# A change to a kernel

A Trainium2 kernel in raw Bass. Each change is traced through the code before it is run; then its result is given, and at the end why.

## The inputs

From the reference program:

~~~python
kernel_name = 'mk_xattn_ffn_d1_seqx_r4_db7af0'
~~~

The reference program's inputs, by name, type and shape:

~~~text
x: float32 [8, 256, 256]
ctx_1024: float32 [8, 77, 256]
itok_BxS_0_1023: int32 [8, 256]
itok_BxS2_0_2047: int32 [8, 77]
L0_xattn_q1_w: float32 [256, 256]
L0_xattn_q2_w: float32 [256, 256]
L0_xattn_kv1_w: float32 [512, 256]
L0_xattn_kv2_w: float32 [512, 256]
L0_xattn_proj_w: float32 [256, 256]
L0_xattn_proj_b: float32 [256]
L0_xattn_norm_w: float32 [256]
L0_xattn_lambda_1: float32 [1, 16, 1, 1]
L0_xattn_lambda_2: float32 [1, 16, 1, 1]
L0_ffn_gate_w: float32 [8, 256]
L0_ffn_gate_up_proj: float32 [8, 2048, 256]
L0_ffn_down_proj: float32 [8, 256, 1024]
~~~

## The kernel

This version passes the check below. Parts that the changes do not touch are left out, as marked.

~~~python
from contextlib import ExitStack
import numpy as np
import concourse.bass as bass
from concourse import mybir
F32 = mybir.dt.float32
BF16 = mybir.dt.bfloat16
F16 = mybir.dt.float16
I32 = mybir.dt.int32
U32 = mybir.dt.uint32
ALU = mybir.AluOpType
ACT = mybir.ActivationFunctionType
AX = mybir.AxisListType
P = 128
B, S, D = 8, 256, 256
SK = 77
H, HD = 16, 16
E, FF = 8, 1024
T = B * S
TT = T // P
TPB = S // P
KC = D // P
# ... lines 22 to 25 left out
NTP = NS * SUB
CANDS = (288, 304, 320, 352, 384, 448, CAP)
# ... lines 28 to 33 stand in the diff
NCH = (W1N + W2N) // CH
EARLY = 4
STG = 2
ATT = [*range(EARLY * NCH), E * NCH - 2, E * NCH - 1]
LATE = [(n, half * CH // 2) for n in range(EARLY * NCH, E * NCH - 2) for half in range(2)]
# ... lines 39 to 46 left out
def moe_attention_kernel(nc, x, ctxT, wqT, wkT, wvT, projT, proj_b, norm_w, lam1, lam2, gateT, w1, w2, out):
    ctx = ExitStack()
    with ctx:
        def sb(name, shape, dt):
            return ctx.enter_context(nc.sbuf_tensor(name, shape, dt))
        def sem(name):
            return ctx.enter_context(nc.semaphore(name))
# ... lines 54 to 74 left out
        setup = carver(tail, EW)
        qst = [big(H * S, BF16).rearrange("p (h q) -> p h q", h=H) for _ in range(2)]
        kst = [big(H * 2 * SK, BF16).rearrange("p (h n) -> p h n", h=H) for _ in range(2)]
        VWP = H * VW + 16
        vp = big(B * VWP).rearrange("p (b n) -> p b n", b=B)
        wq_sb = big(KC * 2 * D).rearrange("p (k n) -> p k n", k=KC)
        bias_bc = big(D)
        gate_sb = big(KC * E).rearrange("p (k n) -> p k n", k=KC)
        bn = big(TPB * 2 * 6).rearrange("p (w t n) -> p w t n", w=2, t=TPB)
        mv = big(TPB * 2 * 2).rearrange("p (w t n) -> p w t n", w=2, t=TPB)
        veps = big(TPB * 3).rearrange("p (w t) -> p w t", w=3)
        rstd = big(TPB * 3).rearrange("p (w t) -> p w t", w=3)
# ... lines 87 to 91 left out
        pj_sb = big(KC * D).rearrange("p (k n) -> p k n", k=KC)
        ots = big(4 * 512).rearrange("p (g n) -> p g n", g=4)
        xa = big(TPB * D).rearrange("p (t n) -> p t n", t=TPB)
        xd = big(TPB * D).rearrange("p (t n) -> p t n", t=TPB)
        mT = big(S, BF16)
# ... lines 97 to 101 left out
        rc = big(2 * H).rearrange("p (a h) -> p a h", a=2)
        lams = big(3 * H).rearrange("p (a h) -> p a h", a=3)
        normw = big(KC)
        negh = big(2)
        xn = att(TPB * D).rearrange("p (t n) -> p t n", t=TPB)
        xnT = att(KC * S).rearrange("p (k n) -> p k n", k=KC)
        qh = att(4 * S, BF16).rearrange("p (m n) -> p m n", m=4)
# ... lines 109 to 116 stand in the diff
        r_rank = after(TT * E).rearrange("p (t e) -> p t e", t=TT)
        r_iota = after(P)
# ... lines 119 to 159 left out
        hT = [ffb(2 * CAP, BF16).rearrange("p (s n) -> p s n", s=2) for _ in range(3)]
        yT = ffb(KC * CAP).rearrange("p (k n) -> p k n", k=KC)
        y_sb = [ffb(D) for _ in range(2)]
        spare = carver(FB[:, 7680:13312], 5632)
        pr = [tail[:, 2 * W1N + 1024 * n:2 * W1N + 1024 * (n + 1)].bitcast(F32) for n in range(4)] + [spare(512) for _ in range(4)]
        late_stage = [tail[:, 2 * W1N + CH * n:2 * W1N + CH * (n + 1)].bitcast(F32) for n in range(LSTG)]
        stage = [FB[:, 3072 + 2 * CH * n:3072 + 2 * CH * (n + 1)].bitcast(F32) for n in range(STG)]
        logits = FB[:, 7168:7168 + 2 * TT * E].bitcast(F32).rearrange("p (t e) -> p t e", t=TT)
# ... lines 168 to 173 stand in the diff
        def turned_bank(n):
            return turn_bank if n < 2 * NS - 1 else bank[0]
        def y_bank(s, kc):
# ... lines 177 to 183 stand in the diff
        ctx_in = sem("ctx_in")
        kvw_in = sem("kvw_in")
        wq_in = sem("wq_in")
        wv_in = sem("wv_in")
        smalls_in = sem("smalls_in")
        zq_out = sem("zq_out")
        pads_out = sem("pads_out")
# ... lines 191 to 197 stand in the diff
        vp_ready = sem("vp_ready")
        pj_ready = sem("pj_ready")
# ... lines 200 to 205 stand in the diff
        xn_ready = sem("xn_ready")
        xt_mm = sem("xt_mm")
        xnT_ready = sem("xnT_ready")
# ... lines 209 to 216 left out
        mT_ready = sem("mT_ready")
        m_in = sem("m_in")
# ... lines 219 to 231 left out
        xm1_ready = sem("xm1_ready")
# ... lines 233 to 271 left out
        kst_in = [[sem(f"kst_in{p}{half}") for half in range(2)] for p in range(2)]
# ... lines 273 to 299 left out
        DVE_PLAN = (
            ("QL", 1, 2), ("MX", 0, 1), ("MX", 1, 1), ("DV", 0, -1), ("MX", 2, 1), ("MX", 3, 1), ("N2", 1, -2), ("LN", 0, 3), ("MX", 4, 1),
            ("MX", 5, 1), ("DV", 1, -1), ("MX", 6, 1), ("MX", 7, 1), ("P1", 0, -1), ("LC", 0, -2), ("MX", 8, 1), ("MX", 9, 1), ("MX", 10, 1),
            ("P2", 0, -1), ("MX", 11, 1), ("NEG", 0, 1), ("QL", 0, 3), ("XL", 0, -2), ("XL", 1, -2), ("P1", 1, -1), ("N2", 0, -1), ("P2", 1, -1),
            ("LC", 1, -2), ("LS", 0, 4))
        POOL_PLAN = (
            ("L", 9, -1), ("L", 10, -1), ("L", 11, -1), ("L", 0, 0), ("RM", 1, -2), ("L", 1, 0), ("L", 2, 0), ("R2", 0, -2), ("R2", 1, -2),
            ("L", 3, 0), ("RS", 0, 3), ("L", 4, 0), ("L", 5, 0), ("L", 6, 0), ("L", 7, 0), ("RS", 1, 3), ("RM", 0, -1), ("L", 8, 0))
# ... lines 308 to 314 stand in the diff
        PE_END = (("X2", Z), ("DT", Z + 2), ("DT", Z + 3), ("X2", Z + 1), ("LG", Z), ("OT", Z + 2), ("PJ", Z + 2), ("OT", Z + 3), ("LG", Z + 1),
                  ("PJ", Z + 3), ("X2", Z + 2), ("X2", Z + 3), ("LG", Z + 2), ("LG", Z + 3))
# ... lines 317 to 321 left out
                    ("X2", Z + 3): 6, ("LG", Z + 3): 1}
        def bank_no(kind, n):
# ... lines 324 to 330 stand in the diff
                            yield kind, i, b + ahead
                        else:
                            rest.append((kind, TPB * (b + ahead) + i))
# ... lines 334 to 339 stand in the diff
        def score_group(g):
            u, t = g // 2, g % 2
            return t, range(3 * u, min(3 * u + 3, H))
# ... lines 343 to 348 left out
        def parts(n):
            _, o, apart = piece(ATT[n])
# ... lines 351 to 354 left out
        def late_parts(j):
            n, at = LATE[j]
            _, o, apart = piece(n)
# ... lines 358 to 363 left out
            return xg[c % 2].bitcast(F32) if LAST <= c < LAST + 2 else y_sb[c % 2]
# ... lines 365 to 389 stand in the diff
                sp.dma_start(stage[n % STG], piece(ATT[n])[0]).then_inc(stage_in[n % STG], 16)
# ... lines 391 to 395 left out
            def load_late(j):
                n, at = LATE[j]
                if j < LSTG:
                    sp.wait_ge(pv_mm, H * B)
# ... lines 400 to 406 left out
            def stack_out(dst, r, parts, a, done):
                rows = dst[a, r * HD:(r + 1) * HD].rearrange("d (j half) n -> j d (half n)", half=2)
                src = parts[:, 2 * a:2 * a + 2, :].rearrange("p m n -> p (m n)")
                sp.dma_start(rows, src).then_inc(done, 16)
            def queries_out(b, a):
                if b >= 2:
                    for half in range(2):
                        sp.wait_ge(qst_in[b % 2][half], 32 * (b // 2))
                sp.wait_ge(qh_ready, 2 * b + a + 1)
                stack_out(qd[b % 2], 0, qh, a, qd_out)
                stack_out(qd[b % 2], 1, qh, a, qd_out)
# ... lines 418 to 436 stand in the diff
            def shifts(b):
# ... lines 438 to 483 stand in the diff
                if kind == "QOL":
                    queries_lo_out(b, i)
                if kind == "XA":
                    load_x(b)
# ... lines 488 to 495 stand in the diff
                    sp.dma_start(out[r:r + P, :], xmid[:, i, :]).then_inc(xm_out[i], 16)
                if kind == "XD" and b == B - 1:
# ... lines 498 to 502 left out
                if kind == "W" and piece_of(b, i) is not None and piece_of(b, i) >= SPLIT_FIRST + STG:
# ... lines 504 to 529 left out
        def _(pool):
            pool_count = [0]
            def step(ins, n=pool_count):
                ins.then_inc(pool_step, 1)
                n[0] += 1
                pool.wait_ge(pool_step, n[0])
# ... lines 536 to 539 left out
            def lo_part(n, quarter):
                hi, lo = parts(n)
                c = slice(quarter * CH // 4, (quarter + 1) * CH // 4)
                pool.wait_ge(w_hi, n + 1)
# ... lines 544 to 550 stand in the diff
                nc.gpsimd.iota(r_tok, [[P, TT]], base=1, channel_multiplier=1, allow_small_or_imprecise_dtypes=True).then_inc(rconst_ready, 1)
# ... lines 552 to 559 left out
            def add_epsilon(w, t, src, src_sem, k, mul, eps, done):
                pool.wait_ge(src_sem, k + 1)
                nc.gpsimd.tensor_scalar(veps[:, w, t:t + 1], src, mul, eps, ALU.mult, ALU.add).then_inc(done, 1)
            def inverse_root(w, t, src_sem, k, done):
                pool.wait_ge(src_sem, k + 1)
                nc.gpsimd.tensor_tensor(rstd[:, w, t:t + 1], veps[:, w, t:t + 1], negh[:, 0:1], ALU.pow).then_inc(done, 1)
            def ln1(b):
                for t in range(TPB):
                    add_epsilon(0, t, mv[:, 0, t, 1:2], ln1_stats, TPB * b + t, 1.0, 1e-5, ln1_var)
# ... lines 569 to 580 stand in the diff
                    lo_part(n, quarter)
            routing_constants()
            for kind, i, b in steps(POOL_PLAN):
                if kind == "RS":
                    add_epsilon(0, i, mv[:, 0, i, 1:2], ln1_stats, TPB * b + i, 1.0, 1e-5, ln1_var)
# ... lines 586 to 594 left out
            for i in range(TPB):
                pool.wait_ge(xm_out[i], 16 * B)
                pool.wait_ge(x2_out[i], 16 * B)
# ... lines 598 to 633 left out
        def _(act):
            def hi_part(n):
# ... lines 636 to 642 stand in the diff
                if 2 * b > 0:
                    act.wait_ge(q_mm, 2 * b)
                nc.scalar.activation(xnT.rearrange("p k n -> p (k n)"), A6[:, :], ACT.Copy).then_inc(xnT_ready, 1)
            def q_hi(b, a):
                act.wait_ge(q_mm, 2 * b + a + 1)
                if 96 * b > 0:
                    act.wait_ge(qd_out, 96 * b)
                nc.scalar.activation(qh[:, 2 * a:2 * a + 2, :].rearrange("p m n -> p (m n)"), (A6, A7)[a][:, :], ACT.Copy).then_inc(qh_ready, 1)
            def mt_copy(b):
                act.wait_ge(mt_mm, b + 1)
                if 32 * b > 0:
                    act.wait_ge(m_in, 32 * b)
                nc.scalar.activation(mT[0:64, :], A6[0:64, 0:S // 2].bitcast(BF16), ACT.Copy).then_inc(mT_ready, 1)
            def exp(b, h):
                n = b * H + h
                act.wait_ge(st_mm, n + 1)
                if n >= 8:
                    act.wait_ge(pv_mm, 4 * (n // 4 - 1))
                nc.scalar.activation(pr[n % 8][0:SK, :], st_bank[h % 2][0:SK, :], ACT.Exp).then_inc(p_ready, 1)
            def ots_copy(b, g):
                act.wait_ge(pv_mm, H * b + 4 * g + 4)
                if TPB * b > 0:
                    act.wait_ge(dt_mm, TPB * b)
                nc.scalar.activation(ots[:, g, :], ot_bank[:, :], ACT.Copy).then_inc(ots_ready, 1)
# ... lines 667 to 671 left out
            def oT_copy(n):
# ... lines 673 to 675 left out
                nc.scalar.activation(oT, bank[bank_no("OT", n)][:, 0:KC * P], ACT.Copy).then_inc(oT_ready, 1)
            def x2_hi(b, i):
# ... lines 678 to 680 left out
                nc.scalar.activation(x2s[:, i, 0, :], x2[:, i, :], ACT.Copy).then_inc(x2h_ready, 1)
            def x2T_copy(n):
                act.wait_ge(x2t_mm, n + 1)
                if n == TT - 1:
                    act.wait_ge(pj_mm, TT)
# ... lines 686 to 712 stand in the diff
                    exp(b, i)
                if kind == "OS":
                    ots_copy(b, i)
                if kind == "XC":
                    xnT_copy(b)
                if kind == "QH":
                    q_hi(b, i)
# ... lines 720 to 731 left out
            def xgT_copy(i):
                act.wait_ge(xgt_mm, i + 1)
                nc.scalar.activation(xgT[0][:, :, i * P:(i + 1) * P], first_bank[i][:, 0:2 * P].bitcast(BF16).rearrange("p (c n) -> p c n", c=4),
                                     ACT.Copy).then_inc(xgT_by_act, 1)
# ... lines 736 to 753 left out
            def hidden_hi(k):
# ... lines 755 to 757 left out
                nc.scalar.activation(hT[k % 3][:, 0, :], hid[k % 2], ACT.Copy).then_inc(hi_ready, 1)
            def yT_copy(s, kc):
# ... lines 760 to 762 left out
                nc.scalar.activation(yT[:, kc, :], y_bank(s, kc)[:, :], ACT.Copy).then_inc(yT_ready[kc], 1)
# ... lines 764 to 777 left out
        def _(dve):
            count = [0]
            def step(ins):
# ... lines 781 to 799 stand in the diff
            ln1_stats_of(0)
# ... lines 801 to 819 stand in the diff
                nc.vector.tensor_tensor(ql[:, m, :].rearrange("p m n -> p (m n)"), (A6, A7)[a][:, :], qh[:, m, :].rearrange("p m n -> p (m n)"),
                                        ALU.subtract).then_inc(ql_ready, 1)
            def maxima(b, g):
                t, heads = score_group(g)
                k = len(heads)
                dve.wait_ge(sc_mm, 12 * b + g + 1)
                nc.vector.tensor_reduce(mx[:, t, :, heads[0]:heads[0] + k].rearrange("p a h -> p h a"),
                                        sc_bank[g % 2][:, 0:2 * SK * k].rearrange("p (h a k) -> p h a k", a=2, k=SK), AX.X, ALU.max).then_inc(mx_ready, 1)
            def negate(b):
                dve.wait_ge(mx_ready, 12 * (b + 1))
                if b > 0:
                    dve.wait_ge(mt_mm, b)
                src = mx.rearrange("p t a h -> p (t a) h")
                hi, lo = (mneg.rearrange("p t a s h -> p (t a) s h")[:, :, k, :] for k in range(2))
                step(nc.vector.tensor_scalar(hi, src, -1.0, None, ALU.mult))
                nc.vector.scalar_tensor_tensor(out=lo, in0=src, scalar=-1.0, in1=hi,
# ... lines 836 to 858 stand in the diff
                    ln1_stats_of(b)
                if kind == "LN":
                    ln1_norm(b)
                if kind == "QL":
                    q_lo(b, i)
                if kind == "MX":
                    maxima(b, i)
# ... lines 866 to 880 left out
                if kind == "P1":
# ... lines 882 to 886 left out
                    nc.vector.scalar_tensor_tensor(out=xmid[:, i, :], in0=bank[bank_no("PJ", n)][:, 0:D], scalar=rstd[:, 2, i:i + 1], in1=xd[:, i, :],
                                                   op0=ALU.mult, op1=ALU.add).then_inc(xm1_ready, 1)
                if kind == "P2":
                    dve.wait_ge(xm1_ready, n + 1)
                    nc.vector.tensor_tensor(xmid[:, i, :], xmid[:, i, :], bias_bc, ALU.add).then_inc(xm_ready, 1)
                    dve.wait_ge(xm_ready, n + 1)
                    step(nc.vector.bn_stats(bn[:, 1, i, :], xmid[:, i, :]))
                    nc.vector.bn_aggr(mv[:, 1, i, :], bn[:, 1, i, :]).then_inc(ln2_stats, 1)
                if kind == "N2":
# ... lines 896 to 899 left out
                    nc.vector.tensor_scalar(x2[:, i, :], xmid[:, i, :], mv[:, 1, i, 0:1], rstd[:, 1, i:i + 1],
                                            ALU.subtract, ALU.mult).then_inc(x2_ready, 1)
                if kind == "XL":
                    dve.wait_ge(x2h_ready, n + 1)
# ... lines 904 to 910 stand in the diff
                        nc.vector.tensor_copy(r_cols, r_iota.unsqueeze(2).broadcast_to([P, P, JL]))
                        for c in range(2):
                            g = slice(c * TT // JL, (c + 1) * TT // JL)
                            nc.vector.tensor_copy(r_toks[:, g, :], r_tok.rearrange("p (g j) -> p g j", j=JL))
                    dve.wait_ge(lg_mm, n + 1)
                    nc.vector.tensor_copy(logits[:, n, :], bank[bank_no("LG", n)][:, 0:E]).then_inc(lg_ready, 1)
# ... lines 917 to 921 left out
            for c, m in ((0, r_m1), (1, r_m2)):
                step(nc.vector.tensor_reduce(m, prev, AX.X, ALU.max))
                if c == 1:
                    nc.vector.tensor_tensor(r_diff, r_m2, r_m1, ALU.subtract).then_inc(route_d, 1)
# ... lines 926 to 1062 left out
        def _(pe):
# ... lines 1064 to 1070 left out
            def transposed_x(b):
                pe.wait_ge(xn_ready, TPB * (b + 1))
                A = bank_for(6, xnT_ready, b + 1)
                for k in range(KC):
                    for t in range(TPB):
                        ins = nc.tensor.transpose(A[:, k * S + t * P:k * S + (t + 1) * P], xn[:, t, k * P:(k + 1) * P], identf[:, :])
                ins.then_inc(xt_mm, 1)
            def queries(b, a):
                pe.wait_ge(wq_in, 16 * KC)
                pe.wait_ge(xnT_ready, b + 1)
                A = bank_for(6 + a, ql_ready, 2 * b + a + 1)
                for half in range(2):
                    m = 2 * a + half
                    for k in range(KC):
                        ins = nc.tensor.matmul(A[:, half * S:(half + 1) * S], wq_sb[:, k, m * P:(m + 1) * P], xnT[:, k, :],
                                               start=(k == 0), stop=(k == KC - 1))
                ins.then_inc(q_mm, 1)
            def scores_for_max(b, g):
                t, heads = score_group(g)
                if g == 0:
# ... lines 1091 to 1097 stand in the diff
                    ins = nc.tensor.matmul(sc_bank[g % 2][:, 2 * SK * n:2 * SK * (n + 1)], qst[b % 2][:, h, t * P:(t + 1) * P], kst[b % 2][:, h, :],
                                           start=True, stop=True)
                ins.then_inc(sc_mm, 1)
            def transposed_max(b):
                pe.wait_ge(mneg_ready, b + 1)
                A = bank_for(6, mT_ready, b + 1)
                for t in range(TPB):
                    ins = nc.tensor.transpose(A[0:64, t * 64:(t + 1) * 64].bitcast(BF16), mneg[:, t].rearrange("p a s h -> p (a s h)"), ident[:, :])
                ins.then_inc(mt_mm, 1)
            def scores(b, h):
# ... lines 1108 to 1113 stand in the diff
                    ins = nc.tensor.matmul(st_bank[h % 2][0:SK, a * S:(a + 1) * S], kst[b % 2][:, h, a * SK:(a + 1) * SK], qst[b % 2][:, h, :],
                                           start=True, stop=True)
                ins.then_inc(st_mm, 1)
            def weighted_values(b, g):
                n = 4 * b + g
                if n == 0:
                    pe.wait_ge(v_ready, B)
                    pe.wait_ge(vp_ready, 2)
# ... lines 1122 to 1128 left out
            def heads_to_tokens(n, i):
                pe.wait_ge(ots_ready, 4 * (n // TPB) + 4)
                for a in range(2):
                    A = bank_for((2 if n == TT - 1 else 5) + a, o_ready, n + 1)
                    for g in range(4):
                        c = a * S + i * P
                        ins = nc.tensor.transpose(A[:, g * P:(g + 1) * P], ots[:, g, c:c + P], identf[:, :])
                ins.then_inc(dt_mm, 1)
            def turned(src, src_sem, n, done, bank_no, taken_by):
                pe.wait_ge(src_sem, n + 1)
                A = bank_for(bank_no, taken_by, n + 1)
                for k in range(KC):
                    ins = nc.tensor.transpose(A[:, k * P:(k + 1) * P], src[:, k * P:(k + 1) * P], identf[:, :])
                ins.then_inc(done, 1)
            def product(src, src_sem, n, weights, width, done, bank_no, taken_by):
                pe.wait_ge(src_sem, n + 1)
                A = bank_for(bank_no, taken_by, n + 1)
                for k in range(KC):
                    ins = nc.tensor.matmul(A[:, 0:width], src[:, k * P:(k + 1) * P], weights[:, k, :], start=(k == 0), stop=(k == KC - 1))
                ins.then_inc(done, 1)
            transposed_x(0)
# ... lines 1150 to 1183 stand in the diff
                    if j == 0:
                        pe.wait_ge(neg_ready, 1)
                        pe.wait_ge(o_ready, TT)
                        pe.wait_ge(lg_ready, TT - 2)
                        pe.wait_ge(ots_ready, 4 * B)
# ... lines 1189 to 1191 left out
                    to = bank[(3, 4)[j % 2]][:, :]
                    nc.tensor.matmul(to, identf[:, :], late_stage[j % LSTG], start=True, stop=False)
                    nc.tensor.matmul(to, nident, late_parts(j)[0], start=False, stop=True).then_inc(diff_mm, 1)
# ... lines 1195 to 1227 left out
            for j in range(2 * TT):
# ... lines 1229 to 1233 left out
                ins = nc.tensor.matmul(bank[2][:, 0:NTP], oneh[:, g, :, o], rtab[:, g, 0, :, o], start=(j == 0), stop=(j == 2 * TT - 1))
            ins.then_inc(route_mm, 1)
            differences(UNITS[3])
            for j in range(2 * TT):
# ... lines 1238 to 1240 left out
                ins = nc.tensor.matmul(bank[1][:, 0:2 * NTP], oneh[:, g, :, o], rtab[:, g, 1:3, :, o].rearrange("p k n -> p (k n)"),
# ... lines 1242 to 1245 left out
            def turned_rows(i):
                pe.wait_ge((xg_in if i < 2 else xg_first)[i % 2], 16)
                A = first_bank[i][:, 0:2 * P].bitcast(BF16)
                for c in range(4):
                    ins = nc.tensor.transpose(A[:, c * P:(c + 1) * P], gathered(i)[:, c * P:(c + 1) * P], ident[:, :])
                ins.then_inc(xgt_mm, 1)
            clamped = "the vector engine bounds the table by min and max before it stores it"
            def slot_table():
                _, v = nc.values_load_multi_w_load_instructions(slot_at[0:1, :], engines=[pe.engine], min_val=0, max_val=(E - 1) * EW,
# ... lines 1255 to 1258 left out
            def up(s, c, at):
# ... lines 1260 to 1276 left out
                for gu in range(2):
                    to = up_bank[k % 2][gu][:, :].shape_from_register(long[s % 2])
                    for z, (kc, wpart, part) in enumerate(terms):
                        o = wpart * W1N + kc * 2 * FF + gu * FF + c * P
                        ins = nc.tensor.matmul(to, wf[:, bass.ds(at + o, P)], xgT[s % 2][:, 2 * part + kc, :].shape_from_register(long[s % 2]),
                                               start=(z == 0), stop=(z == len(terms) - 1))
                ins.then_inc(g_mm, 1)
            def down(s, c, at):
                k = FC * s + c
                pe.wait_ge(lo_ready, k + 1)
                for kc in range(KC):
# ... lines 1288 to 1290 left out
                    to = y_bank(s, kc)[:, :].shape_from_register(long[s % 2])
# ... lines 1292 to 1367 left out
~~~

## The check

Each version is built for the chip and then run in the instruction-level simulator with its race detector on. The run must end, and the outputs must be finite and agree with the reference within bounds. A version can fail by a data race, a semaphore race, a deadlock, NaN or inf, wrong values, a read of memory that it has not written, or a refusal by the build. The simulator fills memory that was never written with NaN and refuses most reads of bytes that still belong to an earlier tile.

## Change 1, to the kernel above

~~~diff
--- before.py
+++ after.py
@@ -28,6 +28,8 @@
 NM = (T - 1) // CANDS[0]
 SCALE = HD ** -0.5
 VW = HD + 1
+BG = B // 2
+KW = BG * SK
 W1N, W2N = KC * 2 * FF, FC * D
 EW = 2 * (W1N + W2N)
 CH = 1024
@@ -109,8 +111,8 @@
         wk_sb = setup(KC * 2 * D).rearrange("p (k n) -> p k n", k=KC)
         wv_sb = setup(KC * D).rearrange("p (k n) -> p k n", k=KC)
         ctx_sb = setup(KC * B * SK).rearrange("p (k n) -> p k n", k=KC)
-        kh = setup(4 * B * SK, BF16).rearrange("p (m n) -> p m n", m=4)
-        kl = setup(4 * B * SK, BF16).rearrange("p (m n) -> p m n", m=4)
+        kh = [setup(4 * KW, BF16).rearrange("p (m n) -> p m n", m=4) for _ in range(2)]
+        kl = [setup(4 * KW, BF16).rearrange("p (m n) -> p m n", m=4) for _ in range(2)]
         after = carver(tail, 2 * W1N)
         oT, x2T, sq_junk = after(KC * P), after(KC * P), after(D)
         split = [after(2 * CH, BF16).rearrange("p (s n) -> p s n", s=2) for _ in range(2)]
@@ -168,6 +170,7 @@
         banks = ctx.enter_context(nc.psum_tensor("bank", [P, 8, 512], F32))
         bank = [banks[:, i, :] for i in range(8)]
         sc_bank, st_bank, v_bank, ot_bank = bank[0:2], bank[2:4], bank[4:6], bank[4]
+        k_bank = [bank[0:4], [*bank[4:6], *bank[2:4]]]
         A5, A6, A7 = bank[5], bank[6], bank[7]
         up_bank, turn_bank = [bank[0:2], bank[2:4]], bank[7]
         first_bank = bank[6], bank[7], bank[5], bank[0]
@@ -177,7 +180,7 @@
             return bank[4 + (KC * s + kc) % 3]
         QROWS = 3 * HD + 2
         qd = [nc.dram_tensor(f"q_parts{p}", [2, QROWS, H, S], BF16, kind="Internal").ap() for p in range(2)]
-        kd = nc.dram_tensor("k_parts", [2, 3 * HD, H, B * SK], BF16, kind="Internal").ap()
+        kd = [nc.dram_tensor(f"k_parts{n}", [2, 3 * HD, H, KW], BF16, kind="Internal").ap() for n in range(2)]
         xs = nc.dram_tensor("x_parts", [T + SUB * P, 2 * D], BF16, kind="Internal").ap()
         wd = nc.dram_tensor("w_parts", [P, 2 * W2N], BF16, kind="Internal").ap()
         const_ready = sem("const_ready")
@@ -191,7 +194,8 @@
         kv_mm = sem("kv_mm")
         kh_ready = sem("kh_ready")
         kl_ready = sem("kl_ready")
-        kd_out = sem("kd_out")
+        kd_out = [sem(f"kd_out{n}") for n in range(2)]
+        kd_again = sem("kd_again")
         v_mm = sem("v_mm")
         v_ready = sem("v_ready")
         zero_ready = sem("zero_ready")
@@ -200,6 +204,7 @@
         stack0_ready = sem("stack0_ready")
         stack1_ready = sem("stack1_ready")
         xa_in = sem("xa_in")
+        x1_in = sem("x1_in")
         ln1_stats = sem("ln1_stats")
         ln1_var = sem("ln1_var")
         ln1_rstd = sem("ln1_rstd")
@@ -308,7 +313,7 @@
         SP_PLAN = (
             ("QI", 1, 1), ("OX", 0, -3), ("OX", 1, -3), ("W", 2, 0), ("QOH", 0, 2), ("OO", 0, -2), ("XD", 0, -1), ("QOL", 0, 2), ("W", 0, 1),
             ("OO", 1, -2), ("QOH", 1, 2), ("QOL", 1, 2), ("XA", 0, 4), ("W", 1, 1), ("QI", 0, 2), ("SH", 0, 1))
-        FIRST = {"XT": 3, "XC": 3, "Q": 2, "QH": 2, "QL": 2, "QOH": 2, "QOL": 2, "QI": 2, "LS": 3, "RS": 3, "LN": 3, "XA": 4, "SC": 1,
+        FIRST = {"XT": 3, "XC": 3, "Q": 3, "QH": 3, "QL": 2, "QOH": 2, "QOL": 2, "QI": 2, "LS": 3, "RS": 3, "LN": 3, "XA": 4, "SC": 1,
                  "MX": 1, "W": 0}
         SPLIT_FIRST = 2
         Z = TT - 4
@@ -324,7 +329,7 @@
             return END_BANK.get((kind, n), {"OT": 5, "PJ": 7, "X2": 7, "LG": 5}[kind])
         def steps(plan, end=None):
             rest = []
-            for b in range(-4, B + 3):
+            for b in range(B + 3):
                 for kind, i, ahead in plan:
                     if FIRST.get(kind, 0) <= b + ahead < B:
                         if end is None or b < B:
@@ -334,6 +339,10 @@
             assert end is None or sorted(rest) == sorted(end)
             for kind, n in end or ():
                 yield kind, n % TPB, n // TPB
+        def keys_written(engine):
+            engine.wait_ge(kd_out[0], 16 * 4)
+            engine.wait_ge(kd_again, 16 * 2)
+            engine.wait_ge(kd_out[1], 16 * 6)
         def piece_of(b, w):
             n = SPLIT_FIRST + 3 * b + w
             return n if n < len(ATT) else None
@@ -365,25 +374,19 @@
         @block.sync
         def _(sp):
             def load_x(b):
-                if 2 * b > 0:
-                    sp.wait_ge(xn_ready, 2 * b)
-                sp.dma_start(xa, x[b * S:(b + 1) * S, :].rearrange("(t p) n -> p t n", p=P)).then_inc(xa_in, 16)
+                if b > 1:
+                    sp.wait_ge(xn_ready, 2 * b if b > 2 else 2)
+                sp.dma_start(xd if b == 1 else xa, x[b * S:(b + 1) * S, :].rearrange("(t p) n -> p t n", p=P)).then_inc(x1_in if b == 1 else xa_in, 16)
             load_x(0)
             for k in range(KC):
                 sp.dma_start(wk_sb[:, k, :], wkT[k * P:(k + 1) * P, :]).then_inc(kvw_in, 16)
                 sp.dma_start(ctx_sb[:, k, :], ctxT[k * P:(k + 1) * P, :]).then_inc(ctx_in, 16)
             for k in range(KC):
                 sp.dma_start(wq_sb[:, k, :], wqT[k * P:(k + 1) * P, :]).then_inc(wq_in, 16)
+            load_x(1)
             for k in range(KC):
                 sp.dma_start(wv_sb[:, k, :], wvT[k * P:(k + 1) * P, :]).then_inc(wv_in, 16)
-            for k in range(KC):
-                sp.dma_start(pj_sb[:, k, :], projT[k * P:(k + 1) * P, :]).then_inc(smalls_in, 16)
-                sp.dma_start(gate_sb[:, k, :], gateT[k * P:(k + 1) * P, :]).then_inc(smalls_in, 16)
-                sp.dma_start(normw[:, k:k + 1], norm_w[k * P:(k + 1) * P, :]).then_inc(smalls_in, 16)
-            load_x(1)
-            sp.dma_start(bias_bc, proj_b.partition_broadcast(P)).then_inc(smalls_in, 16)
-            sp.dma_start(lams[:, 0, :], lam1.partition_broadcast(P)).then_inc(smalls_in, 16)
-            sp.dma_start(lams[:, 1, :], lam2.partition_broadcast(P)).then_inc(smalls_in, 16)
+            load_x(2)
             def load_piece(n):
                 if n >= STG:
                     sp.wait_ge(w_lo, 4 * (n - STG + 1))
@@ -418,19 +421,16 @@
             def queries_lo_out(b, a):
                 sp.wait_ge(ql_ready, 2 * b + a + 1)
                 stack_out(qd[b % 2], 2, ql, a, qd_out)
-            def queries_in(b, half):
+            def keys_in(b, half):
                 heads = slice(half * H // 2, (half + 1) * H // 2)
                 if b >= 2:
                     sp.wait_ge(st_mm, H * (b - 2) + (half + 1) * H // 2)
                 for a in range(2):
-                    if b == 0:
-                        sp.dma_start(kst[0][64 * a:64 * a + 2 * HD, heads, a * SK:(a + 1) * SK],
-                                     kd[a, 0:2 * HD, heads, 0:SK]).then_inc(kst_in[0][half], 16)
-                        sp.dma_start(kst[0][64 * a + 2 * HD:64 * a + 3 * HD, heads, a * SK:(a + 1) * SK],
-                                     kd[a, 0:HD, heads, 0:SK]).then_inc(kst_in[0][half], 16)
-                    else:
-                        sp.dma_start(kst[b % 2][64 * a:64 * a + 3 * HD, heads, a * SK:(a + 1) * SK],
-                                     kd[a, :, heads, b * SK:(b + 1) * SK]).then_inc(kst_in[b % 2][half], 16)
+                    n = b % BG * SK
+                    sp.dma_start(kst[b % 2][64 * a:64 * a + 3 * HD, heads, a * SK:(a + 1) * SK],
+                                 kd[b // BG][a, :, heads, n:n + SK]).then_inc(kst_in[b % 2][half], 16)
+            def queries_in(b, half):
+                heads = slice(half * H // 2, (half + 1) * H // 2)
                 sp.wait_ge(qd_out, 96 * (b + 1))
                 for a in range(2):
                     sp.dma_start(qst[b % 2][64 * a:64 * a + QROWS, heads, :], qd[b % 2][a, :, heads, :]).then_inc(qst_in[b % 2][half], 16)
@@ -438,46 +438,54 @@
                 sp.wait_ge(mT_ready, b + 1)
                 for a in range(2):
                     sp.dma_start(qst[b % 2][64 * a + 48:64 * a + 50, :, :], mT[2 * H * a:2 * H * (a + 1), :]).then_inc(m_in, 16)
-            for n in range(STG):
-                load_piece(n)
             sp.wait_ge(stack0_ready, 1)
             for p in range(2):
                 for a in range(2):
                     sp.dma_start(qd[p][a, 3 * HD:QROWS, :, :].rearrange("r h q -> r (h q)"),
                                  qst[0][0:2].rearrange("p h q -> p (h q)")).then_inc(zq_out, 16)
+            for n in range(STG):
+                load_piece(n)
+            def keys_out(n, a):
+                sp.wait_ge(kh_ready, 4 * n + 2 * a + 2)
+                stack_out(kd[n], 0, kh[n], a, kd_out[n])
+                sp.wait_ge(kl_ready, 4 * n + 2 * a + 2)
+                stack_out(kd[n], 1, kl[n], a, kd_out[n])
             for a in range(2):
-                sp.wait_ge(kh_ready, 4 * a + 4)
-                stack_out(kd, 0, kh, a, kd_out)
-                sp.wait_ge(kl_ready, 2 * a + 2)
-                stack_out(kd, 1, kl, a, kd_out)
+                keys_out(0, a)
             for a in range(2):
                 queries_out(0, a)
                 queries_lo_out(0, a)
-            load_x(2)
-            sp.wait_ge(kd_out, 16 * 4)
             sp.wait_ge(stack0_ready, 3)
             sp.wait_ge(zq_out, 64)
             for half in range(2):
                 queries_in(0, half)
             for a in range(2):
-                stack_out(kd, 2, kh, a, kd_out)
+                stack_out(kd[0], 2, kh[0], a, kd_again)
+            for a in range(2):
+                keys_out(1, a)
+                stack_out(kd[1], 2, kh[1], a, kd_out[1])
             for a in range(2):
                 queries_out(1, a)
                 queries_lo_out(1, a)
-            sp.wait_ge(kd_out, 16 * 6)
+            sp.wait_ge(kd_out[0], 16 * 4)
+            sp.wait_ge(kd_again, 16 * 2)
             sp.wait_ge(stack1_ready, 3)
             for half in range(2):
-                queries_in(1, half)
+                keys_in(1, half)
             for n in range(STG, SPLIT_FIRST + STG):
                 load_piece(n)
+            for half in range(2):
+                queries_in(1, half)
             load_x(3)
             sp.wait_ge(zero_ready, 1)
             for i in range(SUB):
                 sp.dma_start(xs[T + i * P:T + (i + 1) * P, :], o_sb[:, 0, :].bitcast(BF16)).then_inc(pads_out, 16)
                 sp.dma_start(out[T + i * P:T + (i + 1) * P, :], o_sb[:, 0, :]).then_inc(pads_out, 16)
+            sp.wait_ge(kd_out[1], 16 * 6)
             for kind, i, b in steps(SP_PLAN):
                 r = b * S + i * P
                 if kind == "QI":
+                    keys_in(b, i)
                     queries_in(b, i)
                 if kind == "QOH":
                     queries_out(b, i)
@@ -488,8 +496,7 @@
                 if kind == "SH":
                     shifts(b)
                 if kind == "XD":
-                    if b > 0:
-                        sp.wait_ge(xm1_ready, TPB * b)
+                    sp.wait_ge(*((xm1_ready, TPB * b) if b > 0 else (xn_ready, 2 * TPB)))
                     sp.dma_start(xd, x[b * S:(b + 1) * S, :].rearrange("(t p) n -> p t n", p=P)).then_inc(xd_in, 16)
                 if kind == "OO":
                     sp.wait_ge(xm_ready, TPB * b + i + 1)
@@ -544,7 +551,7 @@
                 nc.gpsimd.tensor_tensor(lo[:, c], stage[n % STG][:, c], hi[:, c], ALU.subtract).then_inc(w_lo, 1)
             def routing_constants():
                 pool.wait_ge(v_ready, B)
-                pool.wait_ge(kd_out, 16 * 6)
+                keys_written(pool)
                 step(nc.gpsimd.memset(r_ones, 1.0))
                 nc.gpsimd.iota(r_rank, [[0, TT], [-1, E]], base=E, channel_multiplier=0, allow_small_or_imprecise_dtypes=True).then_inc(rconst_ready, 1)
                 nc.gpsimd.iota(r_iota, [[1, P]], base=0, channel_multiplier=0, allow_small_or_imprecise_dtypes=True).then_inc(rconst_ready, 1)
@@ -569,12 +576,19 @@
                     inverse_root(0, t, ln1_var, TPB * b + t, ln1_rstd)
             ln1(0)
             pool.wait_ge(xn_ready, TPB)
+            for k in range(KC):
+                pool.dma_start(pj_sb[:, k, :], projT[k * P:(k + 1) * P, :]).then_inc(smalls_in, 16)
+                pool.dma_start(gate_sb[:, k, :], gateT[k * P:(k + 1) * P, :]).then_inc(smalls_in, 16)
+                pool.dma_start(normw[:, k:k + 1], norm_w[k * P:(k + 1) * P, :]).then_inc(smalls_in, 16)
+            pool.dma_start(bias_bc, proj_b.partition_broadcast(P)).then_inc(smalls_in, 16)
+            pool.dma_start(lams[:, 0, :], lam1.partition_broadcast(P)).then_inc(smalls_in, 16)
+            pool.dma_start(lams[:, 1, :], lam2.partition_broadcast(P)).then_inc(smalls_in, 16)
+            ln1(1)
             nc.gpsimd.memset(qst[1].rearrange("p h q -> p (h q)").bitcast(F32), 0.0).then_inc(stack1_ready, 1)
             step(nc.gpsimd.memset(kst[1].rearrange("p h n -> p (h n)").bitcast(F32), 0.0))
             nc.gpsimd.memset(kst[1][32:64, :, 0:SK], 1.0).then_inc(stack1_ready, 1)
             nc.gpsimd.memset(kst[1][96:128, :, SK:2 * SK], 1.0).then_inc(stack1_ready, 1)
             pool.wait_ge(stack1_ready, 3)
-            ln1(1)
             ln1(2)
             for n in range(SPLIT_FIRST):
                 for quarter in range(4):
@@ -636,7 +650,7 @@
                 act.wait_ge(stage_in[n % STG], 16 * (n // STG + 1))
                 if n == EARLY * NCH:
                     act.wait_ge(v_ready, B)
-                    act.wait_ge(kd_out, 16 * 6)
+                    keys_written(act)
                 nc.scalar.activation(parts(n)[0], stage[n % STG], ACT.Copy).then_inc(w_hi, 1)
             def xnT_copy(b):
                 act.wait_ge(xt_mm, b + 1)
@@ -686,27 +700,56 @@
                 elif n > 0:
                     act.wait_ge(lg_mm, n)
                 nc.scalar.activation(x2T_of(n), bank[bank_no("X2", n)][:, 0:KC * P], ACT.Copy).then_inc(x2T_ready, 1)
+            def keys_hi(n, m):
+                act.wait_ge(kv_mm, 4 * n + m + 1)
+                nc.scalar.activation(kh[n][:, m, :], k_bank[n][m][:, 0:KW], ACT.Copy, scale=SCALE).then_inc(kh_ready, 1)
+            def values(b):
+                act.wait_ge(v_mm, b + 1)
+                if b == 0:
+                    act.wait_ge(vp_ready, 1)
+                v = vp[0:SK, b, 0:H * VW].rearrange("p (h d) -> p h d", h=H)[:, :, 0:HD]
+                nc.scalar.activation(v, v_bank[b % 2][0:SK, 0:D].rearrange("p (h d) -> p h d", h=H), ACT.Copy).then_inc(v_ready, 1)
             xnT_copy(0)
             for m in range(4):
-                act.wait_ge(kv_mm, m + 1)
-                for n in range(2):
-                    w = B * SK // 2
-                    nc.scalar.activation(kh[:, m, n * w:(n + 1) * w], bank[2 * m + n][:, 0:w], ACT.Copy, scale=SCALE).then_inc(kh_ready, 1)
+                keys_hi(0, m)
             for a in range(2):
                 q_hi(0, a)
+            act.wait_ge(kd_out[0], 16 * 4)
+            act.wait_ge(stack0_ready, 3)
+            for a in range(2):
+                rows = slice(64 * a, 64 * a + 2 * HD), slice(64 * a + 2 * HD, 64 * a + 3 * HD)
+                for to, r in zip(rows, (2 * HD, HD)):
+                    act.dma_start(kst[0][to, :, a * SK:(a + 1) * SK], kd[0][a, 0:r, :, 0:SK]).then_inc(kst_in[0][0], 16)
+            for m in range(4):
+                keys_hi(1, m)
             xnT_copy(1)
-            for n in range(SPLIT_FIRST):
-                hi_part(n)
+            values(0)
+            values(1)
+            hi_part(0)
+            q_hi(1, 0)
+            hi_part(1)
+            q_hi(1, 1)
+            values(2)
+            xnT_copy(2)
+            for b in range(3, 7):
+                values(b)
+            mt_copy(0)
+            act.wait_ge(mT_ready, 1)
             for a in range(2):
-                q_hi(1, a)
-            xnT_copy(2)
+                act.dma_start(qst[0][64 * a + 48:64 * a + 50, :, :], mT[2 * H * a:2 * H * (a + 1), :]).then_inc(m_in, 16)
+            values(7)
+            q_hi(2, 0)
+            exp(0, 0)
+            q_hi(2, 1)
+            hi_part(2)
+            hi_part(3)
             def late_hi_part(j):
                 act.wait_ge(late_in[j % LSTG], 16 * (j // LSTG + 1))
                 nc.scalar.activation(late_parts(j)[0], late_stage[j % LSTG], ACT.Copy).then_inc(late_hi, 1)
             def difference(j):
                 act.wait_ge(diff_mm, j + 1)
                 nc.scalar.activation(late_parts(j)[1], bank[(3, 4)[j % 2]][:, :], ACT.Copy).then_inc(diff_ready, 1)
-            act.wait_ge(kd_out, 16 * 6)
+            keys_written(act)
             for kind, i, b in steps(ACT_PLAN, ACT_END):
                 n = TPB * b + i
                 if kind == "E":
@@ -781,19 +824,21 @@
                 count[0] += 1
                 ins.then_inc(dve_step, 1)
                 dve.wait_ge(dve_step, count[0])
+            def x_of(b):
+                return xd if b == 1 else xa
             def ln1_stats_of(b):
-                dve.wait_ge(xa_in, 16 * (b + 1))
+                dve.wait_ge(*((x1_in, 16) if b == 1 else (xa_in, 16 * max(b, 1))))
                 for t in range(TPB):
                     if b > 0:
                         dve.wait_ge(xn_ready, TPB * b)
-                    step(nc.vector.bn_stats(bn[:, 0, t, :], xa[:, t, :]))
+                    step(nc.vector.bn_stats(bn[:, 0, t, :], x_of(b)[:, t, :]))
                     nc.vector.bn_aggr(mv[:, 0, t, :], bn[:, 0, t, :]).then_inc(ln1_stats, 1)
             def ln1_norm(b):
                 for t in range(TPB):
                     dve.wait_ge(ln1_rstd, TPB * b + t + 1)
                     if b > 0:
                         dve.wait_ge(xt_mm, b)
-                    nc.vector.tensor_scalar(xn[:, t, :], xa[:, t, :], mv[:, 0, t, 0:1], rstd[:, 0, t:t + 1],
+                    nc.vector.tensor_scalar(xn[:, t, :], x_of(b)[:, t, :], mv[:, 0, t, 0:1], rstd[:, 0, t:t + 1],
                                             ALU.subtract, ALU.mult).then_inc(xn_ready, 1)
             for n in range(3):
                 nc.vector.memset(bank[n][:, (462, 462, 308)[n]:512], 0.0).then_inc(bank_ready, 1)
@@ -801,19 +846,20 @@
             ln1_norm(0)
             nc.vector.memset(qst[0].rearrange("p h q -> p (h q)").bitcast(F32), 0.0).then_inc(stack0_ready, 1)
             nc.vector.memset(o_sb[:, 0, :], 0.0).then_inc(zero_ready, 1)
+            def keys_lo(n, m):
+                dve.wait_ge(kh_ready, 4 * n + m + 1)
+                nc.vector.scalar_tensor_tensor(out=kl[n][:, m, :], in0=k_bank[n][m][:, 0:KW], scalar=SCALE, in1=kh[n][:, m, :],
+                                               op0=ALU.mult, op1=ALU.subtract).then_inc(kl_ready, 1)
             step(nc.vector.memset(kst[0].rearrange("p h n -> p (h n)").bitcast(F32), 0.0))
+            keys_lo(0, 0)
             nc.vector.memset(kst[0][32:64, :, 0:SK], 1.0).then_inc(stack0_ready, 1)
+            keys_lo(0, 1)
             nc.vector.memset(kst[0][96:128, :, SK:2 * SK], 1.0).then_inc(stack0_ready, 1)
+            keys_lo(0, 2)
             nc.vector.memset(vp[:, :, 0:H * VW].rearrange("p b (h d) -> p b h d", h=H)[:, :, :, HD], 1.0).then_inc(vp_ready, 1)
             nc.vector.memset(vp[:, :, H * VW:VWP], 1.0).then_inc(vp_ready, 1)
-            for m in range(4):
-                dve.wait_ge(kh_ready, 2 * m + 2)
-                for n in range(2):
-                    w = B * SK // 2
-                    c = slice(n * w, (n + 1) * w)
-                    ins = nc.vector.scalar_tensor_tensor(out=kl[:, m, c], in0=bank[2 * m + n][:, 0:w], scalar=SCALE, in1=kh[:, m, c],
-                                                         op0=ALU.mult, op1=ALU.subtract)
-                ins.then_inc(kl_ready, 1)
+            keys_lo(0, 3)
+            ln1_stats_of(1)
             def q_lo(b, a):
                 dve.wait_ge(qh_ready, 2 * b + a + 1)
                 m = slice(2 * a, 2 * a + 2)
@@ -836,23 +882,27 @@
                                                op0=ALU.mult, op1=ALU.subtract).then_inc(mneg_ready, 1)
             q_lo(0, 0)
             q_lo(0, 1)
-            ln1_stats_of(1)
             ln1_norm(1)
-            for b in range(B):
-                dve.wait_ge(v_mm, b + 1)
-                v = vp[0:SK, b, 0:H * VW].rearrange("p (h d) -> p h d", h=H)[:, :, 0:HD]
-                nc.vector.tensor_copy(v, v_bank[b % 2][0:SK, 0:D].rearrange("p (h d) -> p h d", h=H)).then_inc(v_ready, 1)
+            for m in range(4):
+                keys_lo(1, m)
+            ln1_stats_of(2)
+            ln1_norm(2)
+            for g in range(4):
+                maxima(0, g)
             q_lo(1, 0)
+            for g in range(4, 6):
+                maxima(0, g)
             q_lo(1, 1)
+            for g in range(6, 12):
+                maxima(0, g)
+            negate(0)
             dve.wait_ge(smalls_in, 16 * 9)
             for k in range(KC):
                 nc.vector.tensor_scalar(pj_sb[:, k, :], pj_sb[:, k, :], normw[:, k:k + 1], None, ALU.mult).then_inc(pj_ready, 1)
             step(nc.vector.tensor_tensor(lams[:, 2, :], lams[:, 1, :], lams[:, 0, :], ALU.subtract))
             step(nc.vector.tensor_scalar(lams[:, 2, :], lams[:, 2, :], -0.1, None, ALU.add))
-            ln1_stats_of(2)
-            ln1_norm(2)
-            for g in range(12):
-                maxima(0, g)
+            ln1_stats_of(3)
+            q_lo(2, 0)
             for kind, i, b in steps(DVE_PLAN, DVE_END):
                 n = TPB * b + i
                 if kind == "LS":
@@ -904,7 +954,7 @@
                     nc.vector.tensor_tensor(x2s[:, i, 1, :], x2[:, i, :], x2s[:, i, 0, :], ALU.subtract).then_inc(x2l_ready, 1)
                 if kind == "LC":
                     if n == TT - 5:
-                        dve.wait_ge(kd_out, 16 * 6)
+                        keys_written(dve)
                         dve.wait_ge(v_ready, B)
                         nc.vector.tensor_scalar(nident, identf[:, :], -1.0, None, ALU.mult).then_inc(neg_ready, 1)
                         dve.wait_ge(rconst_ready, 7 + len(CANDS))
@@ -1091,7 +1141,9 @@
                     pe.wait_ge(kl_ready, 4)
                 if g % 4 == 0 and g < 8:
                     pe.wait_ge(qst_in[b % 2][g // 4], 32 * (b // 2 + 1))
-                    pe.wait_ge(kst_in[b % 2][g // 4], 32 * (b // 2 + 1) + (32 if b % 2 == 0 else 0))
+                    keys = 32 * (b // 2 + 1) if b % 2 else 32 * (b // 2) + 64 * (g == 0)
+                    if keys > 0:
+                        pe.wait_ge(kst_in[b % 2][g // 4], keys)
                 if 12 * b + g - 1 > 0:
                     pe.wait_ge(mx_ready, 12 * b + g - 1)
                 for n, h in enumerate(heads):
@@ -1108,6 +1160,7 @@
                 n = H * b + h
                 if h == 0:
                     pe.wait_ge(m_in, 32 * (b + 1))
+                    pe.wait_ge(kl_ready, 8)
                 if n - 1 > 0:
                     pe.wait_ge(p_ready, n - 1)
                 for a in range(2):
@@ -1150,34 +1203,62 @@
             pe.wait_ge(bank_ready, 3)
             pe.wait_ge(kvw_in, 16 * KC)
             pe.wait_ge(ctx_in, 16 * KC)
-            w = B * SK // 2
-            for m in range(4):
-                if m == 3:
-                    pe.wait_ge(xnT_ready, 1)
-                for n in range(2):
+            def keys(n):
+                for m in range(4):
+                    if n == 1 and m >= 2:
+                        pe.wait_ge(kl_ready, m + 1)
                     for k in range(KC):
-                        ins = nc.tensor.matmul(bank[2 * m + n][:, 0:w], wk_sb[:, k, m * P:(m + 1) * P], ctx_sb[:, k, n * w:(n + 1) * w],
+                        ins = nc.tensor.matmul(k_bank[n][m][:, 0:KW], wk_sb[:, k, m * P:(m + 1) * P], ctx_sb[:, k, n * KW:(n + 1) * KW],
                                                start=(k == 0), stop=(k == KC - 1))
-                ins.then_inc(kv_mm, 1)
-            pe.wait_ge(kl_ready, 4)
-            queries(0, 0)
-            queries(0, 1)
-            transposed_x(1)
-            pe.wait_ge(wv_in, 16 * KC)
-            for b in range(B):
-                if b - 1 > 0:
+                    ins.then_inc(kv_mm, 1)
+            def values(b):
+                if b == 0:
+                    pe.wait_ge(wv_in, 16 * KC)
+                if b < 2:
+                    pe.wait_ge(kl_ready, 5 + b)
+                else:
                     pe.wait_ge(v_ready, b - 1)
                 for k in range(KC):
                     ins = nc.tensor.matmul(v_bank[b % 2][0:SK, 0:D], ctx_sb[:, k, b * SK:(b + 1) * SK], wv_sb[:, k, :],
                                            start=(k == 0), stop=(k == KC - 1))
                 ins.then_inc(v_mm, 1)
+            keys(0)
+            queries(0, 0)
+            queries(0, 1)
+            keys(1)
+            transposed_x(1)
+            values(0)
+            values(1)
+            scores_for_max(0, 0)
+            scores_for_max(0, 1)
             queries(1, 0)
+            scores_for_max(0, 2)
+            scores_for_max(0, 3)
             queries(1, 1)
+            scores_for_max(0, 4)
+            scores_for_max(0, 5)
+            values(2)
+            scores_for_max(0, 6)
+            scores_for_max(0, 7)
             transposed_x(2)
+            values(3)
+            scores_for_max(0, 8)
+            scores_for_max(0, 9)
+            values(4)
+            scores_for_max(0, 10)
+            scores_for_max(0, 11)
+            values(5)
+            values(6)
+            transposed_max(0)
+            values(7)
+            queries(2, 0)
+            scores(0, 0)
+            scores(0, 1)
+            queries(2, 1)
+            scores_for_max(1, 0)
+            scores_for_max(1, 1)
             pe.wait_ge(pj_ready, 2)
             pe.wait_ge(smalls_in, 16 * 9)
-            for g in range(12):
-                scores_for_max(0, g)
             unit = [0]
             def differences(n):
                 for j in range(unit[0], unit[0] + n):
~~~

### Trace

1. Hunks in order.
   - BG=4 and KW=308. kh and kl become two buffers of 4*308 bf16 each. `k_bank` is banks 0-3, then 4, 5, 2, 3. kd is split in two, with `kd_out[2]` and `kd_again`.
   - `x1_in` is new: x(1) goes to xd. FIRST raises Q and QH to 3. `steps` starts at b=0. `keys_written` is added.
   - SP: reordered loads, `keys_in` separated from `queries_in`, `keys_out`, and an XD wait.
   - Pool: issues the small loads, with ln1(1) earlier.
   - ACT: `keys_hi`, `values`, DMAs into kst[0] and qst[0], and an unrolled warm-up.
   - DVE: `keys_lo` interleaved, and an unrolled warm-up.
   - PE: changed kst_in counts, a `kl_ready` 8 wait, and an unrolled warm-up.

2. Space. 2 x 4 x 308 equals 4 x 616, so kh and kl keep their total. Taking wk_sb as the first carve of `setup`, the bf16 columns are wk 0-2048, wv 2048-3072, ctx 3072-5536, kh[0] 5536-6768, kh[1] 6768-8000, kl[0] 8000-9232 and kl[1] 9232-10464. Any `setup` carve in the unprinted lines cannot be seen.

3. Does the early `exp(0, 0)` overwrite keys? pr[0] is `tail[:, 2 * W1N ...]`, columns 8192-9216, and ACT writes it before `keys_written(act)`. Those columns lie wholly in kl[0]. ACT has already passed `act.wait_ge(kd_out[0], 16 * 4)`, which covers two kh[0] and two kl[0] stores at full count. The Trainium skill says a DMA's data has landed only at the full increment, and 64 is the full sum of the four. pr[1], which reaches kl[1], is written after `keys_written`.

4. PSUM for the keys. keys(0) fills banks 0-3. keys(1) fills 4 and 5 unguarded, since nothing earlier used them, and takes bank 2 after `kl_ready` 3 and bank 3 after 4. keys_lo(0,2) and keys_lo(0,3) are those readers, and each follows its ACT reader through `kh_ready`. ACT and DVE therefore never share one bank here. values(0) and values(1) wait for kl_ready 5 and 6, the readers of banks 4 and 5; value b>=2 waits v_ready b-1, the copy of b-2. scores(0,0) waits kl_ready 8 for banks 2 and 3. The maxima on banks 0 and 1 stand behind kl_ready 4.

5. Removed waits. `xnT_ready` before m==3 protected bank 6 from key products, and `kl_ready` 4 before queries(0,0) protected the key products in banks 6 and 7 from the queries. Those banks no longer hold keys. `queries` still waits `xnT_ready`.

6. kst counts. ACT issues four DMAs over all heads on kst_in[0][0], so 64. PE at b=0, g=0 waits 64; at g=4 keys=0 and no wait is needed. At b=2, g=0 it waits 96 (64+32) and at g=4 32; at b=4, 128 and 64. Odd b=1 waits 32 and b=3 waits 64. SP's increments for b=2 follow st_mm 8, hence the first 64. No foreign increment can fill a wait.

7. Does ACT's load meet finished stores and a cleared kst[0]? It waits kd_out[0] 64 and stack0_ready 3. Rows 0-31 come from kd rows 0-31 and rows 32-47 from kd rows 0-15, which is kh again. `keys_in(1)` reads row block 2, and SP waits kd_again 32 for it. kd_out[1] receives four plus two stores, 96, before the loop, and b=4 is the first reader of kd[1].

8. qst reuse. `queries_in` lost its st_mm wait, but in the loop `keys_in(b, i)` runs just before it on SP with that wait. The prologue calls are b=0 and 1, which need none beyond stack0_ready and stack1_ready; both remain. qd_out at 96 and 192 is six stores per batch.

9. x buffers. xa_in receives x(0), x(2), x(3): 16, 32, 48, matching `16 * max(b, 1)`. load_x(2) waits xn_ready 2, so xa of batch 0 has been read; load_x(3) waits 6. XD for b=0 waits xn_ready 4, after batch 1 left xd. rstd and mv reuse: pool passes xn_ready 2 before ln1(1), and statistics of batch 2 wait xn_ready 4.

10. Small loads. 2*3+3 = 9 DMAs on the Pool queue give 144, as the waits expect. They neither cast nor transpose. DVE scales pj_sb after 144.

11. Steps lost by starting at b=0. On DVE: NEG(0), QL(0,2) and LS(3), all now explicit. SP loses SH(0), moved to ACT, and W(0,0) and W(1,0), which were pieces 2 and 3 and already loaded by hand. SP's QI(1,1) at b=0 fails FIRST 2 and is called explicitly. Pool has no step with ahead 1. ACT_PLAN and PE_PLAN are left out; the explicit calls are transposed_max(0), queries(2), scores(0,0-1) and scores_for_max(1,0-1), and on ACT mt_copy(0), q_hi(2), exp(0,0) and hi_part(2), hi_part(3).

12. Can the warm-up deadlock? ACT after q_hi(0,1) waits kd_out[0]. SP needs kl_ready 4, and DVE reaches keys_lo(0,3) needing only kh_ready 4. SP's load_x(2) needs xn_ready 2, which depends on load_x(0) and Pool's ln1(0). PE keys(1) needs kl_ready 4; transposed_x(1) needs norm(1), which follows q_lo(0,*), whose qh was made before ACT's wait.

13. Middle of the warm-up. DVE maxima 0-3 need PE groups 0-3. PE's queries(1,0) and queries(1,1) sit after groups 1 and 3, with groups 2 and 3 needing mx_ready 1 and 2. q_lo(1,0) needs q_hi(1,0), which ACT reaches after values(0), values(1) and hi_part(0). q_lo(1,1) needs q_hi(1,1), and PE has issued queries(1,1) by then. values(4) needs v_ready 3, and ACT does values(2) before xnT_copy(2), whose transposed_x(2) precedes it on PE.

14. End of the warm-up. transposed_max(0) needs negate(0), which has all twelve maxima. ACT's values 3-6 come before mt_copy(0), matching PE. values(7) needs v_ready 6, already passed. ACT sends m_in 32 before exp(0,0), so scores(0,0) runs. q_hi(2,0) needs qd_out 192; SP reaches queries_out(1) after keys_out(1). hi_part(2) needs load_piece(2), which needs w_lo 4, and Pool does that before its v_ready 8 wait. scores_for_max(1,0) needs queries_in(1), behind w_lo 8, which also precedes that wait. The chain is open throughout.

15. mT on ACT's own queue: `act.wait_ge(mT_ready, 1)` stands between the copy and its DMA. The max rows 48-49 of qst[0] are replaced after sc_mm, mx, mneg and mt_mm, so no earlier read is open. A later mt_copy waits m_in 32*b.

16. Value copies on ACT: PSUM rows 0-76 go to SBUF, legal for that engine. The vp ones column is disjoint from 0:HD.

17. Weighing: no fault follows from the printed lines. The riskiest new access is exp(0,0) over kl[0], closed by the kd_out[0] 64 wait on ACT. The residual doubt is the unprinted PE and ACT plans and `bank_for`. The forecast is a pass.

Verdict before the run: it passes the check (chance of passing: 82 in 100).

### Result

The version passed the check. It also gave the right result on a Trainium2 chip.

## Why change 1 passed

A near version failed with a semaphore race:

~~~text
SemaphoreRace: SP (I-97) increments semaphore 111:kd_out0 from 64 to 80 and is not ordered after Activation (I-1692)'s wait for it >= 64, which can be met by SP (I-72) (incremented it to 16), SP (I-74) (incremented it to 32), SP (I-76) (incremented it to 48), SP (I-78) (incremented it to 64) and also by SP (I-74) (incremented it to 32), SP (I-76) (incremented it to 48), SP (I-78) (incremented it to 64) and this update: on hardware the wait may pass after either.
~~~

From that version to this one (the hunks that bear on the fault; 4 others are left out):

~~~diff
--- before.py
+++ after.py
@@ -196,4 +196,5 @@
         kl_ready = sem("kl_ready")
         kd_out = [sem(f"kd_out{n}") for n in range(2)]
+        kd_again = sem("kd_again")
         v_mm = sem("v_mm")
         v_ready = sem("v_ready")
@@ -339,4 +340,8 @@
             for kind, n in end or ():
                 yield kind, n % TPB, n // TPB
+        def keys_written(engine):
+            engine.wait_ge(kd_out[0], 16 * 4)
+            engine.wait_ge(kd_again, 16 * 2)
+            engine.wait_ge(kd_out[1], 16 * 6)
         def piece_of(b, w):
             n = SPLIT_FIRST + 3 * b + w
@@ -456,5 +461,5 @@
                 queries_in(0, half)
             for a in range(2):
-                stack_out(kd[0], 2, kh[0], a, kd_out[0])
+                stack_out(kd[0], 2, kh[0], a, kd_again)
             for a in range(2):
                 keys_out(1, a)
@@ -463,5 +468,6 @@
                 queries_out(1, a)
                 queries_lo_out(1, a)
-            sp.wait_ge(kd_out[0], 16 * 6)
+            sp.wait_ge(kd_out[0], 16 * 4)
+            sp.wait_ge(kd_again, 16 * 2)
             sp.wait_ge(stack1_ready, 3)
             for half in range(2):
~~~

The weakest place is ACT's own load of `kst[0]`, which waits `act.wait_ge(kd_out[0], 16 * 4)` while SP runs on.

SP later stores `kh[0]` into `kd[0]` twice more, and before those two stores it waits neither for anything that ACT does after that wait nor for the `kd_out[0]` increments that the wait counts. What keeps this right is `stack_out(kd[0], 2, kh[0], a, kd_again)`. With it, `kd_out[0]` only ever receives four increments of 16, so 64 means that all four stores of `keys_out(0, a)` have landed.

In the near version the same two stores incremented `kd_out[0]`. The message names the first, I-97, taking it from 64 to 80 unordered with ACT's wait I-1692. The wait could then be met by I-74, I-76, I-78 and I-97, without I-72, likely the first `kh[0]` store of `keys_out(0, 0)`. ACT's wait alone then no longer shows that the bytes of `kd[0]` which it loads into `kst[0]` have landed.

The rule is in the message. The Trainium skill's DMA page agrees: with two DMAs in flight on one semaphore, a later one's increments can fill an earlier one's count. `keys_written` and SP's waits follow the split, 64 and 32 in place of 96. The near version on a chip: not run.

The trace in hindsight. The forecast was right. Step 3 decided it with "64 is the full sum of the four"; step 7 counted `kd_again` 32 and `kd_out[1]` 96 correctly. Neither asked whether the two later `kd[0]` stores could fill ACT's 64, so the reason for `kd_again` went unstated, and step 17 named `exp(0,0)` as the riskiest access instead.

Step 14 is false in "values(7) needs v_ready 6, already passed": PE's last earlier such wait is `values(6)`, which gives 5. No cycle follows, since ACT's `values(5)` precedes `mt_copy(0)`. Step 8's "need none beyond stack0_ready and stack1_ready" leaves out the `zq_out` stores, which read `qst[0][0:2]`: `sp.wait_ge(zq_out, 64)` before `queries_in(0, half)` covers them, and the change keeps it.

Steps 2, 3 and 17 lean on left-out carves, plans and `bank_for`. The pass settles those doubts for the simulator, and the chip run gave the right result.

To carry over. When a change adds an early wait for part of a DMA semaphore's total, list every later increment of that semaphore and check that each is ordered after the wait or after the increments that the wait counts, or is counted on a semaphore of its own.
